# A change to a kernel

A Trainium2 kernel in raw Bass. Each change is traced through the code before it is run; then its result is given, and at the end why.

## The inputs

From the reference program:

~~~python
kernel_name = 'mk_gnn_resnorm_d4_gnn_r32_eb3e30'
~~~

The reference program's inputs, by name, type and shape:

~~~text
x: float32 [3125, 64]
src: int32 [103125]
dst: int32 [103125]
edge_attr_16: float32 [103125, 16]
edge_attr_32: float32 [103125, 32]
edge_weight1: float32 [103125, 1]
L0_gnn_globals_: float32 [1, 64]
L0_gnn_We_kernel: float32 [16, 64]
L0_gnn_We_bias: float32 [64]
L0_gnn_epsilon: float32 [1, 1]
L0_gnn_W1: float32 [128, 256]
L0_gnn_b1: float32 [256]
L0_gnn_W2: float32 [256, 64]
L0_gnn_b2: float32 [64]
L1_gnn_u: float32 [16, 1]
L1_gnn_W1: float32 [97, 128]
L1_gnn_b1: float32 [128]
L1_gnn_W2: float32 [128, 64]
L1_gnn_b2: float32 [64]
L2_gnn_Wq: float32 [64, 128]
L2_gnn_bq: float32 [128]
L2_gnn_Wk: float32 [64, 128]
L2_gnn_bk: float32 [128]
L2_gnn_Wv: float32 [64, 128]
L2_gnn_bv: float32 [128]
L2_gnn_We: float32 [32, 128]
L2_gnn_Wp: float32 [128, 64]
L2_gnn_bp: float32 [64]
L2_gnn_ln1_g: float32 [64]
L2_gnn_ln1_b: float32 [64]
L2_gnn_ln2_g: float32 [64]
L2_gnn_ln2_b: float32 [64]
L2_gnn_W1: float32 [64, 64]
L2_gnn_b1: float32 [64]
L2_gnn_W2: float32 [64, 64]
L2_gnn_b2: float32 [64]
L3_gnn_eW1: float32 [129, 128]
L3_gnn_eb1: float32 [128]
L3_gnn_eW2: float32 [128, 128]
L3_gnn_eb2: float32 [128]
L3_gnn_nW1: float32 [192, 128]
L3_gnn_nb1: float32 [128]
L3_gnn_nW2: float32 [128, 64]
L3_gnn_nb2: float32 [64]
~~~

## The kernel

This version passes the check below. Parts that the changes do not touch are left out, as marked.

~~~python
from contextlib import ExitStack
import concourse.bass as bass
from concourse import mybir
P = 128
D = 64
NODES = 3125
BLOCKS = -(-NODES // P)
NP_ = BLOCKS * P
EDGES = 103125
TPC = 4
CH = TPC * P
TILES = 808
EP = TILES * P
CHUNKS = TILES // TPC
DE = 32
RECF = DE + 1
REC = RECF + 1
GB = 5
GROUPS = BLOCKS // GB
BIG = 1.0e38
STREAMS_D, STREAMS_S = 2, 4
UNITS = CHUNKS // 2
RING = 4
LN_EPS = 1e-5
CAP = 20.0
# ... lines 26 to 31 left out
C_EYE, C_BEFORE, C_UPPER, C_IOTA, C_ONES, C_SPARE = 0, P, 2 * P, 3 * P, 4 * P, 5 * P
C_COLS = 5 * P + BLOCKS
class Step:
# ... lines 35 to 38 left out
        self.first = isinstance(i, int) and k == 0
        self.last = (k - 1) % ring
        self.uses = i + k // ring
        self.uses2 = i * (ring // 2) + k // 2
    def landed(self, per_step):
        return (self.uses + 1) * (16 * per_step)
    def landed_before(self, per_step):
        return self.uses * (16 * per_step)
def wait(eng, sem, value):
    if isinstance(value, int) and value <= 0:
        return
    eng.wait_ge(sem, value)
def pipeline(eng, parts, steps=CHUNKS, ring=RING):
    lag = max(d for _, d in parts)
    head = ring + lag + (steps - ring - lag) % ring
    def turn(i, k):
        for part, d in parts:
            if isinstance(i, int) and not 0 <= k - d < steps:
                continue
            part(Step(i, k - d, ring))
    for k in range(head):
        turn(0, k)
    with eng.Fori(0, (steps - head) // ring, 1) as i:
        for k in range(head, head + ring):
            turn(i, k)
    for k in range(steps, steps + lag):
        turn(0, k)
# ... lines 66 to 71 left out
def program(nc, a, out):
# ... lines 73 to 86 left out
    with top:
        def sb(name, shape, dt=F32, ctx=top):
            return ctx.enter_context(nc.sbuf_tensor(name, shape, dt))
        taken_sems = []
        def sem(name):
            taken_sems.append(nc.alloc_semaphore(name=name))
            return taken_sems[-1]
        gate = top.enter_context(nc.semaphore("gate"))
        def hold(eng):
            eng.sem_inc(gate, 1)
# ... lines 97 to 102 left out
        eye = consts[:, C_EYE:C_EYE + P]
        before = consts[:, C_BEFORE:C_BEFORE + P]
# ... lines 105 to 112 left out
        x = sb("x", [P, BLOCKS, D])
        end_i = [sb(f"end_i{k}", [P, BLOCKS], I32) for k in "sd"]
        has = [sb(f"has{k}", [P, BLOCKS]) for k in "sd"]
        count = [sb(f"count{k}", [P, BLOCKS]) for k in "sd"]
        start = [sb(f"start{k}", [P, BLOCKS]) for k in "sd"]
# ... lines 118 to 124 stand in the diff
            for d in shape:
                n *= d
            v = t[0:parts, 0:n]
            return v.rearrange("p (a b) -> p a b", a=shape[0]) if len(shape) == 2 else v
        def tile_cols(ap, t, per):
            return ap.rearrange("f (p t) -> f t p", t=per)[:, t, :]
        def bcast_mid(ap, n):
            return ap.unsqueeze(1).to_broadcast([ap.shape[0], n, ap.shape[-1]])
        def bcast_last(ap, n):
            return ap.unsqueeze(2).to_broadcast([ap.shape[0], ap.shape[1], n])
# ... lines 135 to 138 left out
        lane = [sb(f"lane{k}", [P, TILES], BF16, sort) for k in "sd"]
        blk = [sb(f"blk{k}", [P, TILES], BF16, sort) for k in "sd"]
        iota_b = sb("iota_b", [P, P], BF16, sort)
        def load_keys():
            loaded, split, made = sem("k_loaded"), sem("k_split"), sem("k_made")
            with nc.Block() as block:
                @block.sync
                def _(sp):
                    sp.dma_start(consts[:, :], a["consts"]).then_inc(loaded, 16)
                    sp.dma_start(keys_i[:, 0, :], a["src_cols"]).then_inc(loaded, 16)
                    sp.dma_start(keys_i[:, 1, :], a["dst_cols"]).then_inc(loaded, 16)
                    sp.dma_start(src_i[:, :], a["src_rows"]).then_inc(loaded, 16)
                    sp.dma_start(x[:, :, :], a["x"].rearrange("(b p) f -> p b f", p=P)).then_inc(loaded, 16)
# ... lines 152 to 158 stand in the diff
                                          ALU.bitwise_and).then_inc(split, 1)
                        dve.tensor_scalar(half_i[:, k, 1, :], keys_i[:, k, :], 7, None,
                                          ALU.logical_shift_right).then_inc(split, 1)
                    dve.tensor_copy(eye_b[:, :], eye)
# ... lines 163 to 168 left out
                    last.then_inc(made, 1)
                    dve.wait_ge(made, 1)
        def histograms():
            with ExitStack() as ctx:
# ... lines 173 to 176 left out
                zeroed, lanes, blks, added = sem("h_zeroed"), sem("h_lanes"), sem("h_blks"), sem("h_added")
                final = sem("h_final")
                with nc.Block() as block:
                    @block.vector
                    def _(dve):
                        dve.memset(zero[:, :], 0.0).then_inc(zeroed, 1)
                        for k in range(2):
                            def hot(ch, k=k):
                                wait(dve, added, ch.n + (k * CHUNKS + 1 - RING))
                                dve.tensor_tensor(hot_lane[:, ch.s], bcast_mid(iota_b[:, :], TPC),
                                                  bcast_last(lane[k][:, bass.ds(ch.n * TPC, TPC)], P),
                                                  ALU.is_equal).then_inc(lanes, 1)
                                dve.tensor_tensor(hot_blk[:, ch.s], bcast_mid(iota_b[:, 0:BLOCKS], TPC),
                                                  bcast_last(blk[k][:, bass.ds(ch.n * TPC, TPC)], BLOCKS),
# ... lines 191 to 210 left out
        def starts(sums, final):
            with ExitStack() as ctx:
# ... lines 213 to 216 left out
                keep1 = sb("p_keep1", [P, TILES + BLOCKS], F32, ctx)
                zero = sb("p_zero", [P, 1], F32, ctx)
                copied, prefixed, chain = sem("p_copied"), sem("p_prefixed"), sem("p_chain")
                filled, inited, marked = sem("p_filled"), sem("p_inited"), sem("p_marked")
                read, narrowed, written = sem("p_read"), sem("p_narrowed"), sem("p_written")
                with nc.Block() as block:
                    @block.vector
                    def _(dve):
                        links = [0]
                        def link(ins):
                            links[0] += 1
                            ins.then_inc(chain, 1)
                            dve.wait_ge(chain, links[0])
# ... lines 230 to 233 left out
                        for k in range(2):
                            dve.tensor_copy(count[k][:, :], sums[:, k, 0:BLOCKS]).then_inc(copied, 1)
                        dve.wait_ge(copied, 2)
# ... lines 237 to 261 left out
                    def _(pe):
                        pe.wait_ge(copied, 2)
# ... lines 264 to 268 left out
                    def _(sp):
                        sp.wait_ge(filled, 1)
                        for k in "sd":
                            sp.dma_start(keep_f[k].rearrange("(p f) o -> p (f o)", p=P), keep1[:, :]).then_inc(inited, 16)
# ... lines 273 to 289 left out
        def sort_by_source():
            with ExitStack() as ctx:
# ... lines 292 to 301 left out
                rec = sb("r_rec", [P, RING, TPC, REC], F32, ctx)
# ... lines 303 to 305 left out
                got = [bank(f"r_got{s}", ctx, P, TPC, BLOCKS) for s in range(2)]
                hot_made, eq_made, flipped, flip_copied = sem("r_hot"), sem("r_eq"), sem("r_flip"), sem("r_flipc")
# ... lines 308 to 313 left out
                with nc.Block() as block:
                    @block.sync
                    def _(sp):
                        sp.wait_ge(zero_made, 1)
                        def fetch(ch):
# ... lines 319 to 369 left out
                    def _(pe):
# ... lines 371 to 383 left out
                        def fetch(ch):
# ... lines 385 to 394 left out
                    def _(act):
                        def copy(ch):
                            wait(act, flipped, ch.n + 1)
                            wait(act, got_made, ch.n + 1 - RING)
                            act.copy(hot_t[:, ch.s], flip[ch.p]).then_inc(flip_copied, 1)
                            wait(act, sent[ch.s], ch.landed_before(TPC))
                            act.copy(rec[:, ch.s, :, RECF].bitcast(I32),
                                     keys_i[:, 1, bass.ds(ch.n * TPC, TPC)]).then_inc(id_made, 1)
                        pipeline(act, [(copy, 0)])
                    @block.gpsimd
                    def _(pool):
                        def send(ch):
                            wait(pool, place_cast, ch.n + 1)
                            wait(pool, rec_in[ch.s], ch.landed(1))
                            wait(pool, id_made, ch.n + 1)
                            hold(pool)
                            for t in range(TPC):
                                pool.indirect_dma_start(rec_s, bass.IndirectOffsetOnAxis(place_i[:, ch.s, t:t + 1], 0),
                                                        rec[:, ch.s, t, :], None).then_inc(sent[ch.s], 16)
# ... lines 414 to 419 left out
        def load(pairs, tag):
            done = sem(tag + "_loaded")
# ... lines 422 to 427 left out
        def collect(tag, table, k, agg):
            landed, masked = sem(tag + "_landed"), sem(tag + "_masked")
            with nc.Block() as block:
                @block.gpsimd
                def _(pool):
                    for b in range(BLOCKS):
                        pool.indirect_dma_start(agg[:, b, :], None, table,
                                                bass.IndirectOffsetOnAxis(end_i[k][:, b:b + 1], 0)).then_inc(landed, 16)
                @block.vector
                def _(dve):
                    dve.wait_ge(landed, 16 * BLOCKS)
                    dve.tensor_tensor(agg[:, :, :], agg[:, :, :], bcast_last(has[k][:, :], agg.shape[2]),
                                      ALU.mult).then_inc(masked, 1)
# ... lines 441 to 449 left out
        def norm(tag, src, dst, gain=None, shift=None):
            with ExitStack() as ctx:
# ... lines 452 to 454 left out
                chain, var_made, rooted = sem(tag + "_chain"), sem(tag + "_var"), sem(tag + "_root")
                with nc.Block() as block:
                    @block.vector
                    def _(dve):
                        links = [0]
                        def link(ins):
                            links[0] += 1
                            ins.then_inc(chain, 1)
                            dve.wait_ge(chain, links[0])
# ... lines 464 to 475 left out
                    def _(act):
                        act.wait_ge(var_made, 1)
                        act.activation(stat[:, 3, :], stat[:, 2, :], ACT.Sqrt, bias=eps_col[:, :],
                                       scale=1.0 / D).then_inc(rooted, 1)
        def node_product(tag, src, width, w2, cols, emit):
            with ExitStack() as ctx:
# ... lines 482 to 485 left out
                taken, flipped, copied, made, used = (sem(f"{tag}_{n}") for n in ("taken", "flipped", "copied", "made", "used"))
                with nc.Block() as block:
                    @block.scalar
                    def _(act):
                        def step(g):
                            wait(act, flipped, g)
                            act.copy(part[:, :, :], src[:, bass.ds(g * GB, GB), 0:width]).then_inc(taken, 1)
                            wait(act, flipped, g + 1)
                            wait(act, made, g)
                            act.copy(flat[:, :], flip[:, 0:GB * P]).then_inc(copied, 1)
                        groups(act, step)
                    @block.tensor
                    def _(pe):
                        def step(g):
                            wait(pe, copied, g)
                            wait(pe, taken, g + 1)
                            hold(pe)
                            for b in range(GB):
                                mm = pe.transpose(flip[:, b * P:(b + 1) * P], part[:, b, :], eye)
                            mm.then_inc(flipped, 1)
                            wait(pe, used, g)
                            wait(pe, copied, g + 1)
                            hold(pe)
                            for b in range(GB):
                                mm = pe.matmul(prod[:, b, 0:cols], flat[:, b * P:(b + 1) * P], w2, start=True, stop=True)
                            mm.then_inc(made, 1)
                        groups(pe, step)
                    @block.vector
                    def _(dve):
                        def step(g):
                            wait(dve, made, g + 1)
                            emit(dve, g, prod[:, :, 0:cols]).then_inc(used, 1)
                        groups(dve, step)
        def node_mlp(tag, parts, w2, bias1, bias2, func, dst, add):
            halves = len(w2)
            hid_w = 128 if halves > 1 else w2[0].shape[0]
            with ExitStack() as ctx:
# ... lines 523 to 528 left out
                    wide = max(w for _, w, _ in parts)
                    ctx_flip = ctx.enter_context(nc.psum_tensor(f"{tag}_flipw", [wide, 2 * 512], F32))
                    flip = [flip[0], ctx_flip]
                hid_ps = ctx.enter_context(nc.psum_tensor(f"{tag}_hid", [hid_w, 2 * 512], F32))
                prod = bank(f"{tag}_prod", ctx, P, GB, D)
# ... lines 534 to 549 stand in the diff
                                ins = act.copy(part[i][:, :, :], src[:, bass.ds(g * GB, GB), 0:w])
                                ins.then_inc(taken, 1)
                            wait(act, flipped, g + 1)
                            wait(act, hidden, g * halves)
                            for i, (_, w, _) in enumerate(parts):
                                act.copy(flat[i][:, :], flip[i][0:w, 0:GB * P]).then_inc(copied, 1)
                            for h in range(halves):
                                wait(act, hidden, g * halves + (h + 1))
                                wait(act, made, g)
                                if func == "mish":
                                    wait(act, acted, g * halves + h)
                                    act.activation(tmp[:, 0, :], hid_ps[:, 0:GB * P], ACT.Identity,
# ... lines 562 to 571 stand in the diff
                        groups(act, step)
                    @block.tensor
                    def _(pe):
                        def step(g):
                            wait(pe, copied, g * N)
                            wait(pe, taken, g * N + N)
                            hold(pe)
                            for i, (_, w, _) in enumerate(parts):
                                for b in range(GB):
                                    mm = pe.transpose(flip[i][0:w, b * P:(b + 1) * P], part[i][:, b, :], eye)
                            mm.then_inc(flipped, 1)
                            wait(pe, copied, g * N + N)
                            for h in range(halves):
                                wait(pe, acted, g * halves + h)
                                hold(pe)
# ... lines 587 to 590 left out
                                mm.then_inc(hidden, 1)
                            wait(pe, used, g)
                            wait(pe, acted, g * halves + halves)
                            hold(pe)
                            for b in range(GB):
                                for h in range(halves):
                                    mm = pe.matmul(prod[:, b, :], hid[:, h, b * P:(b + 1) * P], w2[h],
                                                   start=(h == 0), stop=(h == halves - 1))
                            mm.then_inc(made, 1)
                        groups(pe, step)
                    @block.vector
                    def _(dve):
                        def step(g):
                            if func == "mish":
                                for h in range(halves):
                                    n = g * halves + h
                                    y, cap, u, q, r = (tmp[:, j, :] for j in range(5))
                                    wait(dve, lin, n + 1)
                                    dve.tensor_scalar(cap, y, CAP, None, ALU.min).then_inc(capped, 1)
# ... lines 610 to 615 stand in the diff
                                    wait(dve, made, g)
                                    dve.tensor_tensor(hid[:, h, :], q, y, ALU.mult).then_inc(acted, 1)
                            wait(dve, made, g + 1)
                            dve.tensor_tensor(dst[:, bass.ds(g * GB, GB), :], prod[:, :, :],
                                              add[:, bass.ds(g * GB, GB), :], ALU.add).then_inc(used, 1)
                        groups(dve, step)
                        dve.wait_ge(used, GROUPS)
                        dve.tensor_tensor(dst[:, :, :], dst[:, :, :], bcast_mid(bias2, BLOCKS), ALU.add).then_inc(used, 1)
                        dve.wait_ge(used, GROUPS + 1)
        def edges01():
            with ExitStack() as ctx:
                we = sb("e0_we", [32, P], F32, ctx)
                be = sb("e0_be", [P, 1], F32, ctx)
                idx = sb("e0_idx", [P, RING, 2, TPC], I32, ctx)
# ... lines 630 to 637 stand in the diff
                J, W = STREAMS_S, 2 * P
                rec = sb("e1_rec", [P, RING, J, 2, REC], F32, ctx)
                side = sb("e1_side", [P, 2, 2, J, DE], F32, ctx)
                keep1 = sb("e1_keep", [P, RING, W], BF16, ctx)
                fresh = sb("e1_fresh", [P, 2, W], F32, ctx)
                sums = sb("e1_sum", [P, 2, W], F32, ctx)
                tops = sb("e1_top", [P, 2, W], F32, ctx)
                rows1 = sb("e1_rows", [P, 2, J, 2, 2 * DE], F32, ctx)
                flat = [bank(f"e1_flat{s}", ctx, P, W) for s in range(2)]
                back1 = [bank(f"e1_back{s}", ctx, P, 4, P) for s in range(2)]
                zeroed = sem("e0_zeroed")
                with nc.Block() as block:
                    @block.vector
                    def _(dve):
                        dve.memset(we[:, :], 0.0).then_inc(zeroed, 1)
                        dve.wait_ge(zeroed, 1)
# ... lines 654 to 664 stand in the diff
                run0_streams = run0.rearrange("(h u) f -> h u f", h=2)
                attr_halves = a["attr16_t"].rearrange("f (h u) -> h f u", h=2)
                keep_d_halves = keep["d"].rearrange("(h u) -> h u", h=2)
                keep_s_streams = keep["s"].rearrange("(j u) -> j u", j=J)
                src_halves = src_i[:, :].rearrange("p (h t) -> p h t", h=2)
                ids_quarters = ids_s[:, :].rearrange("p (j t) -> p j t", j=J)
                weight_quarters = weight_s[:, :].rearrange("p (j t) -> p j t", j=J)
                with nc.Block() as block:
                    @block.gpsimd
                    def _(pool):
                        def gather(un):
                            wait(pool, got[un.s], un.landed_before(2 * TPC))
                            pool.tensor_copy(idx[:, un.s], src_halves[:, :, bass.ds(un.n * TPC, TPC)]).then_inc(idx_made, 1)
                            wait(pool, idx_made, un.n + 1)
                            wait(pool, z_made, un.n + 1 - RING)
                            hold(pool)
                            for q in range(TPC):
                                for h in range(2):
                                    pool.indirect_dma_start(sent_x[:, un.s, q, h, :], None, a["x"],
                                                            bass.IndirectOffsetOnAxis(idx[:, un.s, h, q:q + 1], 0)
                                                            ).then_inc(got[un.s], 16)
                        pipeline(pool, [(gather, 0)], UNITS, RING)
                    @block.sync
                    def _(sp):
                        def fetch(un):
# ... lines 690 to 699 stand in the diff
                            hold(sp)
                            sp.dma_start(rec[:, un.s], rec_streams[:, bass.ds(un.n * W, W), :]
                                         .rearrange("j (p t) f -> p j (t f)", p=P)).then_inc(in1[un.s], 16)
                            wait(sp, summed, un.n + 1 - RING)
                            hold(sp)
                            wait(sp, fresh_made, un.n + 1 - RING)
# ... lines 706 to 712 stand in the diff
                            wait(pe, summed, un.n - 1)
                            wait(pe, topped, un.n - 1)
                            wait(pe, sided, un.n + 1)
                            hold(pe)
                            for q in range(2):
                                mm = pe.transpose(tile_cols(flat[un.p], q, 2),
# ... lines 719 to 727 stand in the diff
                                mm = pe.matmul(tile_cols(z[un.p], q, TPC),
# ... lines 729 to 741 stand in the diff
                            hold(pe)
                            for q in range(2):
# ... lines 744 to 772 stand in the diff
                                act.copy(rows1[:, un.p, :, :, k * DE:(k + 1) * DE],
                                         back1[un.p][:, 2 * k:2 * k + 2, :].rearrange("p q (j f) -> p j q f", j=J)
                                         ).then_inc(copied1, 1)
# ... lines 776 to 793 stand in the diff
                            dve.tensor_copy(ids_quarters[:, :, tiles], rec[:, un.s, :, :, RECF].bitcast(I32)).then_inc(ids_made, 1)
                            dve.tensor_copy(weight_quarters[:, :, tiles], rec[:, un.s, :, :, DE]).then_inc(ids_made, 1)
                            wait(dve, flat_made, un.n + 1)
                            wait(dve, flipped1, un.n - 1)
                            wait(dve, summed, un.n)
                            dve.tensor_tensor_scan(sums[:, un.p], keep1[:, un.s], flat[un.p],
                                                   0.0 if un.first else sums[:, 1 - un.p, W - 1:W],
                                                   ALU.mult, ALU.add).then_inc(summed, 1)
                            wait(dve, fresh_made, un.n + 1)
                            wait(dve, topped, un.n)
# ... lines 804 to 834 stand in the diff
                we = sb("e2_we", [DE, P], F32, ctx)
                heads = sb("e2_heads", [P, P], F32, ctx)
                idx = sb("e2_idx", [P, RING, TPC], I32, ctx)
                q_g = sb("e2_qg", [P, RING, TPC, P], F32, ctx)
                kv_g = sb("e2_kv", [P, RING, TPC, 2 * P], F32, ctx)
                attr = sb("e2_attr", [DE, RING, CH], F32, ctx)
                keep2 = sb("e2_keep", [P, RING, CH], BF16, ctx)
                qf, qk, low, drop, num, den = (sb("e2_" + n, [P, 2, CH], F32, ctx) for n in
                                               ("qf", "qk", "low", "drop", "num", "den"))
                fresh, pr, fade = (sb("e2_" + n, [P, RING, CH], F32, ctx) for n in ("fresh", "pr", "fade"))
                pv = sb("e2_pv", [P, CH], F32, ctx)
                top_ = sb("e2_top", [P, 2, CH + 1], F32, ctx)
                rows = sb("e2_rows", [P, 2, TPC, 130], F32, ctx)
                q_p, k_p = [bank(f"e2_qp{s}", ctx, P, CH) for s in range(1)], [bank(f"e2_kp{s}", ctx, P, CH) for s in range(2)]
                v_p = [bank(f"e2_vp{s}", ctx, P, CH) for s in range(2)]
                al_p, num_p, den_p = bank("e2_alp", ctx, P, CH), bank("e2_nump", ctx, P, TPC, P), bank("e2_denp", ctx, P, TPC, 2)
                load([(we[:, :], a["L2_We"]), (heads[:, :], a["heads"])], "e2w")
                names = ("idx", "q", "k", "v", "qf", "qk", "al", "fresh", "edge", "top", "low", "rise", "drop", "pr", "fade",
                         "pv", "num", "den", "flip", "copy")
                (idx_made, q_made, k_made, v_made, filled, qk_made, al_made, fresh_made, edge_made, top_made, low_made,
                 rise_made, drop_made, pr_made, fade_made, pv_made, num_made, den_made, flipped, copied) = (
                     sem("e2_s" + n) for n in names)
                got, q_in, loaded, stored = ([sem(f"e2_{n}{s}") for s in range(RING)] for n in ("got", "qi", "ld", "st_"))
                with nc.Block() as block:
                    @block.gpsimd
                    def _(pool):
                        def gather(ch):
                            wait(pool, got[ch.s], ch.landed_before(TPC))
                            pool.tensor_copy(idx[:, ch.s], src_i[:, bass.ds(ch.n * TPC, TPC)]).then_inc(idx_made, 1)
                            wait(pool, idx_made, ch.n + 1)
                            wait(pool, v_made, ch.n + 1 - RING)
                            hold(pool)
                            for t in range(TPC):
                                pool.indirect_dma_start(kv_g[:, ch.s, t, :], None, kv_tab,
                                                        bass.IndirectOffsetOnAxis(idx[:, ch.s, t:t + 1], 0)
                                                        ).then_inc(got[ch.s], 16)
                        pipeline(pool, [(gather, 0)])
                    @block.sync
                    def _(sp):
                        def fetch(ch):
# ... lines 875 to 883 left out
                            wait(sp, fresh_made, ch.n + 1 - RING)
# ... lines 885 to 889 left out
                    def _(pe):
# ... lines 891 to 896 left out
                        def make_qk(ch):
                            wait(pe, q_in[ch.s], ch.landed(1))
# ... lines 899 to 903 left out
                            wait(pe, got[ch.s], ch.landed(TPC))
                            wait(pe, loaded[ch.s], ch.landed(2))
# ... lines 906 to 917 left out
                        def turn(ch):
                            wait(pe, num_made, ch.n + 1)
                            wait(pe, den_made, ch.n + 1)
                            wait(pe, copied, ch.n * 2)
# ... lines 922 to 926 left out
                            mm.then_inc(flipped, 1)
                        pipeline(pe, [(make_qk, 0), (make_al, 1), (make_v, 1), (turn, 3)])
                    @block.scalar
                    def _(act):
                        def front(ch):
                            wait(act, loaded[ch.s], ch.landed(2))
                            wait(act, drop_made, ch.n + 1 - RING)
                            act.activation(fresh[:, ch.s], keep2[:, ch.s], ACT.Copy, bias=-BIG, scale=BIG).then_inc(fresh_made, 1)
                        def weigh(ch):
                            wait(act, low_made, ch.n + 1)
                            wait(act, den_made, ch.n + 1 - RING)
                            act.activation(pr[:, ch.s], low[:, ch.p], ACT.Exp, scale=D ** -0.5).then_inc(pr_made, 1)
                            wait(act, drop_made, ch.n + 1)
                            act.activation(fade[:, ch.s], drop[:, ch.p], ACT.Exp, scale=D ** -0.5).then_inc(fade_made, 1)
                        def store(ch):
                            wait(act, flipped, ch.n + 1)
                            wait(act, stored[ch.p], (ch.uses2) * 16)
                            act.copy(rows[:, ch.p, :, 0:P], num_p).then_inc(copied, 1)
                            act.copy(rows[:, ch.p, :, P:130], den_p).then_inc(copied, 1)
                            wait(act, copied, ch.n * 2 + 2)
# ... lines 947 to 952 left out
                    def _(dve):
                        dve.memset(top_[:, 1, CH:CH + 1], 0.0).then_inc(edge_made, 1)
                        def front(ch):
                            wait(dve, q_made, ch.n + 1)
                            wait(dve, loaded[ch.s], ch.landed(2))
                            wait(dve, qk_made, ch.n)
                            dve.tensor_tensor_scan(qf[:, ch.p], keep2[:, ch.s], q_p[0],
                                                   0.0 if ch.first else qf[:, 1 - ch.p, CH - 1:CH],
                                                   ALU.mult, ALU.add).then_inc(filled, 1)
                            wait(dve, filled, ch.n + 1)
                            wait(dve, k_made, ch.n + 1)
                            wait(dve, al_made, ch.n - 1)
                            dve.tensor_tensor(qk[:, ch.p], qf[:, ch.p], k_p[ch.p], ALU.mult).then_inc(qk_made, 1)
# ... lines 966 to 999 left out
        def edges3():
            with ExitStack() as ctx:
# ... lines 1002 to 1009 left out
                af, zs, h1, h2, scan = (sb("e3_" + n, [P, 2, CH], F32, ctx) for n in ("af", "zs", "h1", "h2", "scan"))
# ... lines 1011 to 1020 left out
                got, a_in = ([sem(f"e3_{n}{s}") for s in range(RING)] for n in ("got", "ai"))
                kept, stored = [sem(f"e3_kp{s}") for s in range(RING)], [sem(f"e3_st{s}") for s in range(2)]
                with nc.Block() as block:
# ... lines 1024 to 1037 left out
                    def _(sp):
                        def fetch(ch):
# ... lines 1040 to 1049 left out
                    def _(pe):
# ... lines 1051 to 1069 left out
                        def turn_out(ch):
                            wait(pe, scanned, ch.n + 1)
                            wait(pe, copied, ch.n - 1)
                            hold(pe)
                            for t in range(TPC):
                                mm = pe.transpose(back[ch.p][:, t * P:(t + 1) * P], cols(scan[:, ch.p], t), eye)
                            mm.then_inc(flipped, 1)
                        pipeline(pe, [(turn_a, 0), (turn_b, 0), (second, 1), (turn_out, 2)])
                    @block.scalar
                    def _(act):
                        def first(ch):
# ... lines 1081 to 1125 left out
        def small(tag, build):
            chain = sem(tag + "_chain")
# ... lines 1128 to 1135 left out
        def bias_column(tag, w_rows, vec, base, dst, ctx):
            halves = len(dst)
            ps = ctx.enter_context(nc.psum_tensor(tag + "_ps", [P, halves], F32))
            made, added = sem(tag + "_made"), sem(tag + "_added")
# ... lines 1140 to 1233 left out
        def tables2():
            with ExitStack() as ctx:
# ... lines 1236 to 1238 left out
                bias = sb("t2_bias", [P, 3 * P], F32, ctx)
# ... lines 1240 to 1362 left out
~~~

## The check

Each version is built for the chip and then run in the instruction-level simulator with its race detector on. The run must end, and the outputs must be finite and agree with the reference within bounds. A version can fail by a data race, a semaphore race, a deadlock, NaN or inf, wrong values, a read of memory that it has not written, or a refusal by the build. The simulator fills memory that was never written with NaN and refuses most reads of bytes that still belong to an earlier tile.

## Change 1, to the kernel above

~~~diff
--- before.py
+++ after.py
@@ -118,7 +118,6 @@
         mark_i = [sb(f"mark_i{k}", [P, BLOCKS], I32) for k in "sd"]
         spans = [sb("span_s", [P, STREAMS_S - 1, BLOCKS]), sb("span_d", [P, STREAMS_D - 1, BLOCKS])]
         eps_col = sb("eps_col", [P, 1])
-        two = sb("two", [P, 1])
         def bank(name, ctx, parts, *shape, dt=F32):
             t = ctx.enter_context(nc.psum_tensor(name, [P, 512 * 4 // (2 if dt == BF16 else 4)], dt))
             n = 1
@@ -152,7 +151,6 @@
                 @block.vector
                 def _(dve):
                     dve.memset(eps_col[:, :], LN_EPS)
-                    dve.memset(two[:, :], 2.0)
                     dve.wait_ge(loaded, 80)
                     for k in range(2):
                         dve.tensor_scalar(half_i[:, k, 0, :], keys_i[:, k, :], P - 1, None,
@@ -534,16 +532,14 @@
                 hid = sb(f"{tag}_hid_s", [hid_w, halves, GB * P], F32, ctx)
                 tmp = sb(f"{tag}_tmp", [hid_w, 5, GB * P], F32, ctx) if func == "mish" else None
                 names = ("taken", "flipped", "copied", "hidden", "acted", "made", "used", "capped", "exped", "lin", "chain",
-                         "lifted", "logged", "inverted")
-                (taken, flipped, copied, hidden, acted, made, used, capped, exped, lin, chain, lifted, logged,
+                         "lifted", "summed", "inverted")
+                (taken, flipped, copied, hidden, acted, made, used, capped, exped, lin, chain, lifted, lifted2,
                  inverted) = (
                     sem(f"{tag}_{n}") for n in names)
                 N = len(parts)
                 with nc.Block() as block:
                     @block.scalar
                     def _(act):
-                        if func == "mish":
-                            act.preload_act_table_set("natural_log_exp_and_others")
                         def step(g):
                             wait(act, flipped, g)
                             for i, (src, w, _) in enumerate(parts):
@@ -562,10 +558,6 @@
                                                    bias=bias1[h]).then_inc(lin, 1)
                                     wait(act, capped, g * halves + (h + 1))
                                     act.activation(tmp[:, 2, :], tmp[:, 1, :], ACT.Exp).then_inc(exped, 1)
-                                    wait(act, lifted, g * halves + (h + 1))
-                                    act.activation(tmp[:, 1, :], tmp[:, 3, :], ACT.Ln, bias=two[:, :]).then_inc(logged, 1)
-                                    wait(act, logged, g * halves + (h + 1))
-                                    act.activation(tmp[:, 4, :], tmp[:, 1, :], ACT.Exp, scale=-1.0).then_inc(inverted, 1)
                                 else:
                                     act.activation(hid[:, h, :], hid_ps[:, 0:GB * P], func,
                                                    bias=bias1[h]).then_inc(acted, 1)
@@ -610,6 +602,9 @@
                                     wait(dve, exped, n + 1)
                                     dve.scalar_tensor_tensor(q, u, 2.0, u, ALU.add, ALU.mult).then_inc(lifted, 1)
                                     wait(dve, lifted, n + 1)
+                                    dve.tensor_scalar(cap, q, 2.0, None, ALU.add).then_inc(lifted2, 1)
+                                    wait(dve, lifted2, n + 1)
+                                    dve.reciprocal(r, cap).then_inc(inverted, 1)
                                     wait(dve, inverted, n + 1)
                                     dve.tensor_tensor(q, q, r, ALU.mult).then_inc(chain, 1)
                                     wait(dve, chain, n + 1)
@@ -630,8 +625,9 @@
                 sent_x = sb("e0_x", [P, RING, TPC, 2, D], F32, ctx)
                 attr = sb("e0_attr", [32, RING, CH], F32, ctx)
                 keep0 = sb("e0_keep", [P, RING, CH], BF16, ctx)
-                y, cap, u, w, ln, r, t, m, scan = (sb("e0_" + n, [P, 2, CH], F32, ctx) for n in
-                                                   ("y", "cap", "u", "w", "ln", "r", "t", "m", "scan"))
+                y = sb("e0_y", [P, RING, CH], F32, ctx)
+                cap, u, w, den, r, t, m, scan = (sb("e0_" + n, [P, 2, CH], F32, ctx) for n in
+                                                 ("cap", "u", "w", "den", "r", "t", "m", "scan"))
                 rows0 = sb("e0_rows", [P, 2, 2, TPC, D], F32, ctx)
                 z = [bank(f"e0_z{s}", ctx, P, CH) for s in range(2)]
                 back0 = [bank(f"e0_back{s}", ctx, P, TPC, P) for s in range(2)]
@@ -654,11 +650,11 @@
                 load([(we[0:16, 0:D], a["L0_We_kernel"]), (we[16:32, D:P], a["L0_We_kernel"]),
                       (be[0:D, :], a["L0_We_bias"].rearrange("(p o) -> p o", o=1)),
                       (be[D:P, :], a["L0_We_bias"].rearrange("(p o) -> p o", o=1))], "e0w")
-                (idx_made, z_made, y_made, cap_made, u_made, w_made, ln_made, r_made, t_made, m_made, scanned, flipped0,
-                 copied0) = (sem("e0_" + n) for n in ("si", "sz", "sy", "sc", "su", "sw", "sl", "sr", "st", "sm", "ss", "sf", "so"))
+                (idx_made, z_made, y_made, cap_made, u_made, w_made, den_made, r_made, t_made, m_made, scanned, flipped0,
+                 copied0) = (sem("e0_" + n) for n in ("si", "sz", "sy", "sc", "su", "sw", "sd", "sr", "st", "sm", "ss", "sf", "so"))
                 flat_made, fresh_made, summed, topped, flipped1, copied1, ids_made, sided = (
                     sem("e1_" + n) for n in ("sf", "sr", "ss", "st", "sb", "sc", "si", "sd"))
-                got, in0, in1 = ([sem(f"e01_{n}{s}") for s in range(RING)] for n in ("got", "in0", "in1"))
+                got, in0, in1, in_keep0 = ([sem(f"e01_{n}{s}") for s in range(RING)] for n in ("got", "in0", "in1", "ik"))
                 out0, out1 = ([sem(f"e01_{n}{s}") for s in range(2)] for n in ("out0", "out1"))
                 rec_streams = rec_s.rearrange("(j u) f -> j u f", j=J)
                 run1_streams = run1.rearrange("(j u) f -> j u f", j=J)
@@ -690,10 +686,6 @@
                             wait(sp, z_made, un.n + 1 - RING)
                             hold(sp)
                             sp.dma_start(attr[:, un.s], attr_halves[:, :, bass.ds(un.n * CH, CH)]).then_inc(in0[un.s], 16)
-                            wait(sp, scanned, un.n + 1 - RING)
-                            hold(sp)
-                            sp.dma_start(keep0[:, un.s], keep_d_halves[:, bass.ds(un.n * CH, CH)].unsqueeze(1)
-                                         .to_broadcast([2, D, CH])).then_inc(in0[un.s], 16)
                             wait(sp, sided, un.n + 1 - RING)
                             hold(sp)
                             wait(sp, ids_made, (un.n + 1 - RING) * 2)
@@ -706,7 +698,12 @@
                             hold(sp)
                             sp.dma_start(keep1[:, un.s], keep_s_streams[:, bass.ds(un.n * W, W)].unsqueeze(1)
                                          .to_broadcast([J, DE, W])).then_inc(in1[un.s], 16)
-                        pipeline(sp, [(fetch, 0)], UNITS, RING)
+                        def fetch_keep0(un):
+                            wait(sp, scanned, un.n + 1 - RING)
+                            hold(sp)
+                            sp.dma_start(keep0[:, un.s], keep_d_halves[:, bass.ds(un.n * CH, CH)].unsqueeze(1)
+                                         .to_broadcast([2, D, CH])).then_inc(in_keep0[un.s], 16)
+                        pipeline(sp, [(fetch, 0), (fetch_keep0, 2)], UNITS, RING)
                     @block.tensor
                     def _(pe):
                         def turn_in(un):
@@ -719,9 +716,10 @@
                                                   side[:, un.p, q].rearrange("p j f -> p (j f)"), eye)
                             mm.then_inc(flat_made, 1)
                         def make_z(un):
-                            wait(pe, in0[un.s], un.landed(2))
+                            wait(pe, in0[un.s], un.landed(1))
                             wait(pe, got[un.s], un.landed(2 * TPC))
                             wait(pe, y_made, un.n - 1)
+                            wait(pe, cap_made, un.n - 1)
                             hold(pe)
                             pe.matmul(z[un.p], we[:, :], attr[:, un.s], start=True, stop=False)
                             for q in range(TPC):
@@ -729,13 +727,7 @@
                                                sent_x[:, un.s, q].rearrange("p h f -> p (h f)"), eye,
                                                start=False, stop=(q == TPC - 1))
                             mm.then_inc(z_made, 1)
-                        def turn_out(un):
-                            wait(pe, scanned, un.n + 1)
-                            wait(pe, copied0, un.n - 1)
-                            hold(pe)
-                            for q in range(TPC):
-                                mm = pe.transpose(back0[un.p][:, q, :], tile_cols(scan[:, un.p], q, TPC), eye)
-                            mm.then_inc(flipped0, 1)
+                        def turn_out1(un):
                             wait(pe, summed, un.n + 1)
                             wait(pe, topped, un.n + 1)
                             wait(pe, copied1, (un.n - 1) * 2)
@@ -744,29 +736,24 @@
                                 pe.transpose(back1[un.p][:, q, :], tile_cols(sums[:, un.p], q, 2), eye)
                                 mm = pe.transpose(back1[un.p][:, 2 + q, :], tile_cols(tops[:, un.p], q, 2), eye)
                             mm.then_inc(flipped1, 1)
-                        pipeline(pe, [(turn_in, 0), (make_z, 0), (turn_out, 1)], UNITS, RING)
+                        def turn_out0(un):
+                            wait(pe, scanned, un.n + 1)
+                            wait(pe, copied0, un.n - 1)
+                            hold(pe)
+                            for q in range(TPC):
+                                mm = pe.transpose(back0[un.p][:, q, :], tile_cols(scan[:, un.p], q, TPC), eye)
+                            mm.then_inc(flipped0, 1)
+                        pipeline(pe, [(turn_out0, 4), (turn_in, 0), (make_z, 0), (turn_out1, 2)], UNITS, RING)
                     @block.scalar
                     def _(act):
-                        act.preload_act_table_set("natural_log_exp_and_others")
-                        def front(un):
-                            wait(act, in1[un.s], un.landed(2))
-                            wait(act, topped, un.n - 1)
-                            wait(act, flat_made, un.n - 1)
-                            act.copy(side[:, un.p], rec[:, un.s, :, :, 0:DE].rearrange("p j q f -> p q j f")).then_inc(sided, 1)
-                            act.activation(fresh[:, un.p], keep1[:, un.s], ACT.Copy, bias=-BIG, scale=BIG).then_inc(fresh_made, 1)
-                            wait(act, z_made, un.n + 1)
-                            wait(act, m_made, un.n - 1)
-                            act.activation(y[:, un.p], z[un.p], ACT.Identity, bias=be[:, :]).then_inc(y_made, 1)
-                            wait(act, cap_made, un.n + 1)
-                            wait(act, w_made, un.n - 1)
-                            act.activation(u[:, un.p], cap[:, un.p], ACT.Exp).then_inc(u_made, 1)
-                            wait(act, w_made, un.n + 1)
-                            wait(act, r_made, un.n - 1)
-                            act.activation(ln[:, un.p], w[:, un.p], ACT.Ln, bias=two[:, :]).then_inc(ln_made, 1)
-                            wait(act, ln_made, un.n + 1)
-                            wait(act, t_made, un.n - 1)
-                            act.activation(r[:, un.p], ln[:, un.p], ACT.Exp, scale=-1.0).then_inc(r_made, 1)
-                        def rear(un):
+                        def store0(un):
+                            wait(act, flipped0, un.n + 1)
+                            wait(act, out0[un.p], un.uses2 * 16)
+                            act.copy(rows0[:, un.p], back0[un.p].rearrange("p t (h f) -> p h t f", h=2)).then_inc(copied0, 1)
+                            wait(act, copied0, un.n + 1)
+                            act.dma_start(run0_streams[:, bass.ds(un.n * CH, CH), :].rearrange("h (p t) f -> p h (t f)", p=P),
+                                          rows0[:, un.p]).then_inc(out0[un.p], 16)
+                        def store1(un):
                             wait(act, flipped1, un.n + 1)
                             wait(act, out1[un.p], un.uses2 * 16)
                             for k in range(2):
@@ -776,18 +763,57 @@
                             wait(act, copied1, (un.n + 1) * 2)
                             act.dma_start(run1_streams[:, bass.ds(un.n * W, W), :].rearrange("j (p t) f -> p j (t f)", p=P),
                                           rows1[:, un.p]).then_inc(out1[un.p], 16)
-                            wait(act, flipped0, un.n + 1)
-                            wait(act, out0[un.p], un.uses2 * 16)
-                            act.copy(rows0[:, un.p], back0[un.p].rearrange("p t (h f) -> p h t f", h=2)).then_inc(copied0, 1)
-                            wait(act, copied0, un.n + 1)
-                            act.dma_start(run0_streams[:, bass.ds(un.n * CH, CH), :].rearrange("h (p t) f -> p h (t f)", p=P),
-                                          rows0[:, un.p]).then_inc(out0[un.p], 16)
-                        pipeline(act, [(front, 0), (rear, 1)], UNITS, RING)
+                        def front1(un):
+                            wait(act, in1[un.s], un.landed(2))
+                            wait(act, flat_made, un.n - 1)
+                            act.copy(side[:, un.p], rec[:, un.s, :, :, 0:DE].rearrange("p j q f -> p q j f")).then_inc(sided, 1)
+                            wait(act, topped, un.n - 1)
+                            act.activation(fresh[:, un.p], keep1[:, un.s], ACT.Copy, bias=-BIG, scale=BIG).then_inc(fresh_made, 1)
+                        def bias(un):
+                            wait(act, z_made, un.n + 1)
+                            wait(act, m_made, un.n + 1 - RING)
+                            act.activation(y[:, un.s], z[un.p], ACT.Identity, bias=be[:, :]).then_inc(y_made, 1)
+                        def lift(un):
+                            wait(act, w_made, un.n + 1)
+                            wait(act, r_made, un.n - 1)
+                            act.activation(den[:, un.p], w[:, un.p], ACT.Copy, bias=2.0).then_inc(den_made, 1)
+                        def expo(un):
+                            wait(act, cap_made, un.n + 1)
+                            wait(act, w_made, un.n - 1)
+                            act.activation(u[:, un.p], cap[:, un.p], ACT.Exp).then_inc(u_made, 1)
+                        pipeline(act, [(store0, 4), (front1, 0), (bias, 1), (lift, 2), (expo, 1), (store1, 3)], UNITS, RING)
                         for s in range(2):
                             act.wait_ge(out0[s], uses_of(s, UNITS, 2) * 16)
                             act.wait_ge(out1[s], uses_of(s, UNITS, 2) * 16)
                     @block.vector
                     def _(dve):
+                        def square(un):
+                            wait(dve, u_made, un.n + 1)
+                            wait(dve, den_made, un.n - 1)
+                            wait(dve, t_made, un.n - 1)
+                            dve.scalar_tensor_tensor(w[:, un.p], u[:, un.p], 2.0, u[:, un.p], ALU.add,
+                                                     ALU.mult).then_inc(w_made, 1)
+                        def bound(un):
+                            wait(dve, z_made, un.n + 1)
+                            wait(dve, u_made, un.n - 1)
+                            dve.tensor_scalar(cap[:, un.p], z[un.p], be[:, :], CAP, ALU.add, ALU.min).then_inc(cap_made, 1)
+                        def mish(un):
+                            wait(dve, den_made, un.n + 1)
+                            dve.reciprocal(r[:, un.p], den[:, un.p]).then_inc(r_made, 1)
+                            wait(dve, r_made, un.n + 1)
+                            wait(dve, w_made, un.n + 1)
+                            dve.tensor_tensor(t[:, un.p], w[:, un.p], r[:, un.p], ALU.mult).then_inc(t_made, 1)
+                            wait(dve, t_made, un.n + 1)
+                            wait(dve, y_made, un.n + 1)
+                            wait(dve, scanned, un.n - 1)
+                            dve.tensor_tensor(m[:, un.p], t[:, un.p], y[:, un.s], ALU.mult).then_inc(m_made, 1)
+                            wait(dve, m_made, un.n + 1)
+                            wait(dve, in_keep0[un.s], un.landed(1))
+                            wait(dve, scanned, un.n)
+                            wait(dve, flipped0, un.n - 1)
+                            dve.tensor_tensor_scan(scan[:, un.p], keep0[:, un.s], m[:, un.p],
+                                                   0.0 if un.first else scan[:, 1 - un.p, CH - 1:CH],
+                                                   ALU.mult, ALU.add).then_inc(scanned, 1)
                         def layer1(un):
                             wait(dve, in1[un.s], un.landed(2))
                             tiles = bass.ds(un.n * 2, 2)
@@ -804,31 +830,7 @@
                             dve.tensor_tensor_scan(tops[:, un.p], fresh[:, un.p], flat[un.p],
                                                    -BIG if un.first else tops[:, 1 - un.p, W - 1:W],
                                                    ALU.add, ALU.max).then_inc(topped, 1)
-                        def front(un):
-                            wait(dve, y_made, un.n + 1)
-                            wait(dve, u_made, un.n - 1)
-                            dve.tensor_scalar(cap[:, un.p], y[:, un.p], CAP, None, ALU.min).then_inc(cap_made, 1)
-                            wait(dve, u_made, un.n + 1)
-                            wait(dve, ln_made, un.n - 1)
-                            wait(dve, t_made, un.n - 1)
-                            dve.scalar_tensor_tensor(w[:, un.p], u[:, un.p], 2.0, u[:, un.p], ALU.add,
-                                                     ALU.mult).then_inc(w_made, 1)
-                        def rear(un):
-                            wait(dve, w_made, un.n + 1)
-                            wait(dve, r_made, un.n + 1)
-                            wait(dve, scanned, un.n - 1)
-                            dve.tensor_tensor(t[:, un.p], w[:, un.p], r[:, un.p], ALU.mult).then_inc(t_made, 1)
-                            wait(dve, t_made, un.n + 1)
-                            wait(dve, y_made, un.n + 1)
-                            dve.tensor_tensor(m[:, un.p], t[:, un.p], y[:, un.p], ALU.mult).then_inc(m_made, 1)
-                            wait(dve, m_made, un.n + 1)
-                            wait(dve, in0[un.s], un.landed(2))
-                            wait(dve, scanned, un.n)
-                            wait(dve, flipped0, un.n - 1)
-                            dve.tensor_tensor_scan(scan[:, un.p], keep0[:, un.s], m[:, un.p],
-                                                   0.0 if un.first else scan[:, 1 - un.p, CH - 1:CH],
-                                                   ALU.mult, ALU.add).then_inc(scanned, 1)
-                        pipeline(dve, [(layer1, 0), (front, 0), (rear, 1)], UNITS, RING)
+                        pipeline(dve, [(square, 2), (bound, 1), (mish, 3), (layer1, 1)], UNITS, RING)
                         dve.wait_ge(ids_made, UNITS * 2)
         def edges2():
             with ExitStack() as ctx:
~~~

### Trace

1. The hunks, in order.
- `two` [P,1] and its memset are removed.
- `node_mlp`: `logged` becomes `lifted2`, the preload goes, ACT's Ln/Exp pair goes, and DVE gains an add of 2.0 and a `reciprocal`.
- `edges01` buffers: `y` goes from 2 slots to RING, and `ln` becomes `den`.
- Semaphores: `ln_made` becomes `den_made`, and `in_keep0` (4) is new.
- SP: the `keep0` load becomes `fetch_keep0`, lag 2.
- PE: `make_z` takes `landed(1)` and a `cap_made` wait; `turn_out` splits into `turn_out0` (lag 4, first) and `turn_out1` (lag 2).
- ACT: six parts, lags 4,0,1,2,1,3.
- DVE: `square` 2, `bound` 1, `mish` 3, `layer1` 1; `bound` now reads PSUM `z`.

2. Removed names. Both printed Ln users of `two` are deleted, as are `logged`, `ln` and `ln_made`. Uses in omitted lines cannot be seen. The preload only selected a table; the Trainium skill's ScalarE page says a back-end pass places a load before each activation that needs one.

3. `node_mlp`, n=0: ACT writes tmp1's exp into tmp2 (`exped`=1). DVE makes q=u(u+2) (`lifted`=1), waits, and writes `cap`=q+2 over tmp1. Is tmp1 still being read by ACT's Exp? `wait(dve, exped, n + 1)` stands before, so no. `lifted2`=1 is waited on before `reciprocal(r, cap)`, and `inverted`=1 before q*r. At n=1 the min overwrites tmp1 after that `inverted` wait. Arithmetic: exp(-ln(q+2)) = 1/(q+2), the same factor. CAP=20 keeps u near 4.9e8 and q near 2.4e17, finite.

4. Pipeline counts with UNITS=101, RING=4. Lag 4: head = 8+(93%4=1)=9, loop 23 trips, 9+92=101. Lag 3: 7+(94%4=2)=9. Lag 2: 6+(95%4=3)=9. All divide exactly. `mish` of unit 0 runs at k=3 and `layer1` of unit 0 at k=1, both in the integer head, so `un.first` is true there. At the drain, k=104 gives `turn_out0` and `store0` unit 100. Loop turns 9..12 keep slots fixed because each trip adds 4.

5. Does any turn form a cycle? Take turn k.
- PE: `turn_out0(k-4)` needs `mish(k-4)`, DVE turn k-1. `turn_in(k)` needs `front1(k)`, ACT turn k, whose only predecessor there is `store0(k-4)`, fed by PE's first part. `make_z(k)` needs `bias(k-2)` and `bound(k-2)`, both of turn k-1. `turn_out1(k-2)` needs `layer1(k-2)`, turn k-1, and `copied1` of unit k-4, ACT turn k-1.
- ACT: `lift(k-2)` needs `square(k-2)` and `expo(k-1)` needs `bound(k-1)`, both DVE turn k. `store1(k-3)` needs PE turn k-1.
- DVE: `square(k-2)` needs `expo(k-2)`, ACT turn k-1; `mish(k-3)` needs `lift(k-3)`, ACT turn k-1, keep0 of k-3 from SP turn k-1, and `flipped0` of unit k-5, PE turn k-1; `layer1(k-1)` needs `turn_in(k-1)`, `front1(k-1)` and `flipped1` of unit k-3, all turn k-1.
Within a turn DVE feeds ACT, and ACT and PE alternate; DVE needs nothing from turn k of either. No cycle, first trips included, where non-positive integer waits vanish.

6. SP. `fetch(k)` needs `z_made`, `sided`, `summed` of unit k-4 and `ids_made` of `layer1(k-4)`, DVE turn k-3. `fetch_keep0(k-2)` needs `scanned` of unit k-6, DVE turn k-3. Neither blocks. `in0` now gets one DMA per unit and both its remaining waits match: `landed(1)`=16 at unit 0, 32 at unit 4. `in_keep0[s]` is filled once per unit; the next DMA into that slot follows `scanned`, whose scan waited for the prior 16. So no two in-flight DMAs share a count on `in0` or `in_keep0`.

7. Slot reuse, unit 10 (p=0, s=2).
- `cap[0]`: `bound` waits `u_made`>=9, so Exp of unit 8 is done.
- `u[0]`: `w_made`>=9. `w[0]`: `den_made`>=9 and `t_made`>=9 cover both readers of unit 8.
- `den[0]`: `r_made`>=9, the reciprocal of unit 8.
- `r[0]` and `t[0]`: `mish(9)` already waited `t_made`>=10 and `m_made`>=10.
- `y[2]`: `m_made`>=7, so unit 6 is consumed. The RING slots leave room for `bias` to run two turns ahead of `mish`.
- `scan[0]`: `flipped0`>=9; carry column by `scanned`>=10. `m[0]`: `scanned`>=9.
- `side[0]`: `flat_made`>=9; `fresh[0]`: `topped`>=9, now after the copy, which does not need it.
- `z[0]`: `y_made`>=9 and `cap_made`>=9, covering both readers of unit 8.

8. Reading `z` on two engines. `bias(n)` on ACT and `bound(n)` on DVE both wait for `z_made`; nothing orders them and both read bank `z[p]`. The Trainium skill's PSUM page says ScalarE and VectorE reads of one bank and quadrant raise a collision on silicon, reads included. Is this a failure here? The check runs the simulator with a race detector. No write is involved, so the values cannot differ by order unless the detector counts read against read. Printed lines do not settle that; it remains the open risk, on any schedule where the two overlap.

9. Operand legality. `bound` has one PSUM tensor input, an SBUF [P,1] pointer `be` and an immediate: one PSUM tensor, as VectorE requires. `be` is loaded before this block. `reciprocal` is SBUF fp32. `ACT.Copy` with `bias=2.0` has the form of the `fresh` line. In `mish`, `y` is z+be uncapped, as before.

10. Space: `y` adds 4 KiB per partition; the `edges01` tiles come to about 85 KiB, below `edges2`'s roughly 96 KiB. PSUM stays at eight banks (z, back0, flat, back1, two each). Four more semaphores are small growth.

11. Weighing: counts, turns and reuse all close. The riskiest new access is DVE's read of `z[p]`; its overwrite is closed by `wait(pe, cap_made, un.n - 1)`. The unordered read beside ACT leaves a possible bank conflict, ranked as possible rather than certain. The forecast is a pass, with that conflict as the main alternative.

Verdict before the run: it passes the check (chance of passing: 64 in 100).

### Result

The version failed with a data race.

~~~text
PsumBankConflict: PSUM bank conflict (core 0): Activation READ(e0_z0) and the earlier DVE READ(e0_z0) both use PSUM bank 0, partitions 0-31, and nothing orders them: the earlier instruction is DVE instruction #2882 and engine Activation is only synchronized with DVE instructions through #2881.
Prior Instruction I-3340 : DVE TensorScalarPtr wait:S[e0_sz]>=1 out=[dt.float32@e0_cap_set:[[1024, 128], [1, 512]]] in=[dt.float32@e0_z0_set:[[512, 128], [1, 512]], dt.float32@e0_be_set:[[1, 128], [1, 1]], 20] op0=AluOpType.add reverse0=False op1=AluOpType.min reverse1=False apply_transpose=False is_tensor_scalar_addr=False is_scalar_tensor_tensor=False is_tensor_tensor_scan=False negate_second_output=False  update:S[e0_sc]++1
Current Instruction I-2928 : ACT Activation wait:S[e0_sz]>=1 out=[dt.float32@e0_y_set:[[2048, 128], [1, 512]]] in=[dt.float32@e0_z0_set:[[512, 128], [1, 512]], dt.float32@e0_be_set:[[1, 128], [1, 1]], 1, 0] func=ActivationFunctionType.Identity  update:S[e0_sy]++1
~~~

## Trying a fix

Step 8 found this: I-3340 is `bound` of unit 0 and I-2928 is `bias` of unit 0, both waiting only `e0_sz`>=1 and reading `e0_z0` in bank 0. Activation knows DVE through #2881, not #2882. `bias` must wait for `cap_made` of its own unit.

~~~diff
--- before.py
+++ after.py
@@ -773,4 +773,5 @@
                             wait(act, z_made, un.n + 1)
                             wait(act, m_made, un.n + 1 - RING)
+                            wait(act, cap_made, un.n + 1)
                             act.activation(y[:, un.s], z[un.p], ACT.Identity, bias=be[:, :]).then_inc(y_made, 1)
                         def lift(un):
~~~

The new wait puts every `bias` read after the `bound` read of the same unit; `make_z` already holds the overwrite behind both. `bound(k-1)` stands in DVE turn k behind `square(k-2)`, which needs only ACT turn k-1, and `expo(k-1)` already asks for the same count, so no cycle arises. No space or semaphore is added. The remaining risk is a later fault, perhaps in left-out lines, that this early stop hid. Chance of passing: 86 in 100.

The patched version passed the check.

The run confirms that the added `cap_made` wait ends the conflict and builds no deadlock; the patched version was not run on a chip. The patch cures the fault, giving up any overlap of `bias` and `bound` on one unit. It makes `expo`'s `cap_made` wait redundant. A `y_made` wait in `bound` would be another place. "needs only ACT turn k-1" is false: `square(k-2)` also waits for `t_made`, from DVE turn k-1.

## Why change 1 failed

The deciding rule is the Trainium skill's PSUM page's: two engines on one bank and quadrant at the same time collide, reads included. A shared wait on the producer gives no order between them. Before the change, DVE `front` waited for `y_made` and took `y[:, un.p]` from SBUF, so ACT was the one reader of `z`.

A chip would be harmed wherever the reads overlap: the page records `PSUM_COLLISION`, with colliding readers mostly getting wrong data. This kernel on a chip: not run.

The trace in hindsight. Step 8 found the place and then discounted it. It said "nothing orders them" and cited the PSUM page's rule, "reads included", but went on: "No write is involved, so the values cannot differ by order unless the detector counts read against read." The clause about values contradicts the cited page, on which colliding readers mostly get wrong data.

Step 11 ranked the fault as possible rather than certain. Step 8's "on any schedule where the two overlap" misleads too: the detector judges order, and the pair was unordered on every schedule until the patched version.

Step 7's "covering both readers" concerned only the overwrite by PE. Step 6 has a slip without bearing on the result: `in0` keeps one printed wait, in `make_z`, not two; the scan's wait moved to `in_keep0`.

To carry over. When an edit makes a second engine read or write a PSUM bank and quadrant that another engine already uses, look for an order between the two accesses themselves, by one semaphore or through a chain of waits. A shared wait on the producer alone leaves them unordered. The checker refused two unordered reads of one bank and quadrant, and by the PSUM page such reads collide where they overlap in time.
